# Residual add of the first half moved from the Vector engine into the output projection's PSUM accumulation, with the eviction moved to the Scalar engine

A Trainium2 kernel in raw Bass, reviewed for correctness before it was run.

## The reference

~~~python
import numpy as np
import jax
import jax.numpy as jnp
def _softmax(x, axis=-1):
    return jax.nn.softmax(x, axis=axis)
def _gelu(x):
    return jax.nn.gelu(x, approximate=True)
def _silu(x):
    return jax.nn.silu(x)
def _sigmoid(x):
    return jax.nn.sigmoid(x)
def _layernorm(x, axis=-1, eps=1e-05):
    m = jnp.mean(x, axis=axis, keepdims=True)
    v = jnp.var(x, axis=axis, keepdims=True)
    return (x - m) / jnp.sqrt(v + eps)
def _scatter_add(tgt, idx, src, axis=0):
    return tgt.at[idx].add(src)
def _segment_sum(src, seg, n):
    return jax.ops.segment_sum(src, seg, n)
kernel_name = 'mk_seq_preln_d1_jaxref_r4_b929b8'
def setup_inputs(seed: int=0):
    np.random.seed(seed)
    _w = jnp.asarray
    def _L0_attn_setup():
        import jax, jax.numpy as jnp
        import numpy as np
        DIM = 256
        D_STATE = 16
        D_CONV = 4
        EXPAND = 2
        D_INNER = EXPAND * DIM
        def _mamba_forward(x, W_in, conv_w, conv_b, W_x, W_dt, b_dt, A_log, D, W_out):
            b, seq_len, _ = x.shape
            x_and_res = x @ W_in.T
            xp, res = jnp.split(x_and_res, 2, axis=-1)
            xc = jnp.swapaxes(xp, 1, 2)
            xc = jax.lax.conv_general_dilated(xc, conv_w, window_strides=(1,), padding=[(D_CONV - 1, 0)], dimension_numbers=('NCH', 'OIH', 'NCH'), feature_group_count=D_INNER)
            xc = xc + conv_b[None, :, None]
            xc = jnp.swapaxes(xc, 1, 2)
            xc = jax.nn.silu(xc)
            ssm = xc @ W_x.T
            B = ssm[..., :D_STATE]
            C = ssm[..., D_STATE:2 * D_STATE]
            dt = ssm[..., 2 * D_STATE:]
            dt = jax.nn.softplus(dt @ W_dt.T + b_dt)
            A = -jnp.exp(A_log)
            def step(h, inp):
                xt, dt_t, B_t, C_t = inp
                A_disc = jnp.exp(A[None, None, :] * dt_t[:, :, None])
                h = A_disc * h + dt_t[:, :, None] * B_t[:, None, :] * xt[:, :, None]
                y_t = jnp.einsum('bed,bd->be', h, C_t) + D * xt
                return (h, y_t)
            h0 = jnp.zeros((b, D_INNER, D_STATE), dtype=x.dtype)
            xs = (jnp.swapaxes(xc, 0, 1), jnp.swapaxes(dt, 0, 1), jnp.swapaxes(B, 0, 1), jnp.swapaxes(C, 0, 1))
            _, ys = jax.lax.scan(step, h0, xs)
            y = jnp.swapaxes(ys, 0, 1)
            y = jax.nn.silu(y + res)
            return y @ W_out.T
        key = jax.random.key(seed)
        ks = jax.random.split(key, 9)
        b, seq = (2, 512)
        s = lambda k, shape, fan: jax.random.normal(k, shape, dtype=jnp.float32) * (1.0 / np.sqrt(fan))
        x = jax.random.normal(ks[0], (b, seq, DIM), dtype=jnp.float32)
        W_in = s(ks[1], (2 * D_INNER, DIM), DIM)
        conv_w = s(ks[2], (D_INNER, 1, D_CONV), D_CONV)
        conv_b = jnp.zeros((D_INNER,), dtype=jnp.float32)
        W_x = s(ks[3], (2 * D_STATE + 1, D_INNER), D_INNER)
        W_dt = s(ks[4], (D_INNER, 1), 1)
        b_dt = jnp.zeros((D_INNER,), dtype=jnp.float32)
        A_log = jnp.log(jnp.arange(1, D_STATE + 1, dtype=jnp.float32))
        D = jnp.ones((D_INNER,), dtype=jnp.float32)
        W_out = s(ks[5], (DIM, D_INNER), D_INNER)
        return {'x': x, 'W_in': W_in, 'conv_w': conv_w, 'conv_b': conv_b, 'W_x': W_x, 'W_dt': W_dt, 'b_dt': b_dt, 'A_log': A_log, 'D': D, 'W_out': W_out}
    _L0_attn_in = _L0_attn_setup()
    def _L0_ffn_setup():
        import jax, jax.numpy as jnp
        import numpy as np
        D_IN, D_HID = (256, 1024)
        def _ternary(key, shape):
            return jax.random.randint(key, shape, -1, 2).astype(jnp.float32)
        def _tlin(x, w, s):
            return jnp.einsum('bsi,oi->bso', x, w) * s
        key = jax.random.key(seed)
        ks = jax.random.split(key, 12)
        inv = lambda fan: 1.0 / np.sqrt(fan).astype(np.float32)
        return {'x': jax.random.normal(ks[0], (4, 512, D_IN), dtype=jnp.float32), 'w1_w': _ternary(ks[1], (D_HID, D_IN)), 'w1_s': jax.random.uniform(ks[2], (D_HID,), dtype=jnp.float32) * inv(D_IN), 'w2_w': _ternary(ks[3], (D_HID, D_IN)), 'w2_s': jax.random.uniform(ks[4], (D_HID,), dtype=jnp.float32) * inv(D_IN), 'h1_w': _ternary(ks[5], (D_HID, D_HID)), 'h1_s': jax.random.uniform(ks[6], (D_HID,), dtype=jnp.float32) * inv(D_HID), 'h2_w': _ternary(ks[7], (D_HID, D_HID)), 'h2_s': jax.random.uniform(ks[8], (D_HID,), dtype=jnp.float32) * inv(D_HID), 'w3_w': _ternary(ks[9], (D_IN, D_HID)), 'w3_s': jax.random.uniform(ks[10], (D_IN,), dtype=jnp.float32) * inv(D_HID)}
    _L0_ffn_in = _L0_ffn_setup()
    _d = {'L0_attn_x': _L0_attn_in['x'], 'L0_attn_W_in': _L0_attn_in['W_in'], 'L0_attn_conv_w': _L0_attn_in['conv_w'], 'L0_attn_conv_b': _L0_attn_in['conv_b'], 'L0_attn_W_x': _L0_attn_in['W_x'], 'L0_attn_W_dt': _L0_attn_in['W_dt'], 'L0_attn_b_dt': _L0_attn_in['b_dt'], 'L0_attn_A_log': _L0_attn_in['A_log'], 'L0_attn_D': _L0_attn_in['D'], 'L0_attn_W_out': _L0_attn_in['W_out'], 'L0_ffn_w1_w': _L0_ffn_in['w1_w'], 'L0_ffn_w1_s': _L0_ffn_in['w1_s'], 'L0_ffn_w2_w': _L0_ffn_in['w2_w'], 'L0_ffn_w2_s': _L0_ffn_in['w2_s'], 'L0_ffn_h1_w': _L0_ffn_in['h1_w'], 'L0_ffn_h1_s': _L0_ffn_in['h1_s'], 'L0_ffn_h2_w': _L0_ffn_in['h2_w'], 'L0_ffn_h2_s': _L0_ffn_in['h2_s'], 'L0_ffn_w3_w': _L0_ffn_in['w3_w'], 'L0_ffn_w3_s': _L0_ffn_in['w3_s']}
    _x0 = _d['L0_attn_x']
    _d['L0_attn_x'] = jax.random.normal(jax.random.fold_in(jax.random.key(seed), 1), (4, 2048, 256), dtype=_x0.dtype)
    del _x0
    return _d
def reference(L0_attn_x, L0_attn_W_in, L0_attn_conv_w, L0_attn_conv_b, L0_attn_W_x, L0_attn_W_dt, L0_attn_b_dt, L0_attn_A_log, L0_attn_D, L0_attn_W_out, L0_ffn_w1_w, L0_ffn_w1_s, L0_ffn_w2_w, L0_ffn_w2_s, L0_ffn_h1_w, L0_ffn_h1_s, L0_ffn_h2_w, L0_ffn_h2_s, L0_ffn_w3_w, L0_ffn_w3_s):
    def _L0_attn_ref(x, W_in, conv_w, conv_b, W_x, W_dt, b_dt, A_log, D, W_out):
        import jax, jax.numpy as jnp
        import numpy as np
        DIM = 256
        D_STATE = 16
        D_CONV = 4
        EXPAND = 2
        D_INNER = EXPAND * DIM
        def _mamba_forward(x, W_in, conv_w, conv_b, W_x, W_dt, b_dt, A_log, D, W_out):
            b, seq_len, _ = x.shape
            x_and_res = x @ W_in.T
            xp, res = jnp.split(x_and_res, 2, axis=-1)
            xc = jnp.swapaxes(xp, 1, 2)
            xc = jax.lax.conv_general_dilated(xc, conv_w, window_strides=(1,), padding=[(D_CONV - 1, 0)], dimension_numbers=('NCH', 'OIH', 'NCH'), feature_group_count=D_INNER)
            xc = xc + conv_b[None, :, None]
            xc = jnp.swapaxes(xc, 1, 2)
            xc = jax.nn.silu(xc)
            ssm = xc @ W_x.T
            B = ssm[..., :D_STATE]
            C = ssm[..., D_STATE:2 * D_STATE]
            dt = ssm[..., 2 * D_STATE:]
            dt = jax.nn.softplus(dt @ W_dt.T + b_dt)
            A = -jnp.exp(A_log)
            def step(h, inp):
                xt, dt_t, B_t, C_t = inp
                A_disc = jnp.exp(A[None, None, :] * dt_t[:, :, None])
                h = A_disc * h + dt_t[:, :, None] * B_t[:, None, :] * xt[:, :, None]
                y_t = jnp.einsum('bed,bd->be', h, C_t) + D * xt
                return (h, y_t)
            h0 = jnp.zeros((b, D_INNER, D_STATE), dtype=x.dtype)
            xs = (jnp.swapaxes(xc, 0, 1), jnp.swapaxes(dt, 0, 1), jnp.swapaxes(B, 0, 1), jnp.swapaxes(C, 0, 1))
            _, ys = jax.lax.scan(step, h0, xs)
            y = jnp.swapaxes(ys, 0, 1)
            y = jax.nn.silu(y + res)
            return y @ W_out.T
        return _mamba_forward(x, W_in, conv_w, conv_b, W_x, W_dt, b_dt, A_log, D, W_out)
    def _L0_ffn_ref(x, w1_w, w1_s, w2_w, w2_s, h1_w, h1_s, h2_w, h2_s, w3_w, w3_s):
        import jax, jax.numpy as jnp
        import numpy as np
        D_IN, D_HID = (256, 1024)
        def _ternary(key, shape):
            return jax.random.randint(key, shape, -1, 2).astype(jnp.float32)
        def _tlin(x, w, s):
            return jnp.einsum('bsi,oi->bso', x, w) * s
        h = jax.nn.silu(_tlin(x, w1_w, w1_s)) * _tlin(x, w2_w, w2_s)
        h = jax.nn.gelu(_tlin(h, h1_w, h1_s), approximate=False)
        h = jax.nn.gelu(_tlin(h, h2_w, h2_s), approximate=False)
        return _tlin(h, w3_w, w3_s)
    x = L0_attn_x
    x = x + _L0_attn_ref(_layernorm(x, axis=-1), L0_attn_W_in, L0_attn_conv_w, L0_attn_conv_b, L0_attn_W_x, L0_attn_W_dt, L0_attn_b_dt, L0_attn_A_log, L0_attn_D, L0_attn_W_out)
    x = x + _L0_ffn_ref(_layernorm(x, axis=-1), L0_ffn_w1_w, L0_ffn_w1_s, L0_ffn_w2_w, L0_ffn_w2_s, L0_ffn_h1_w, L0_ffn_h1_s, L0_ffn_h2_w, L0_ffn_h2_s, L0_ffn_w3_w, L0_ffn_w3_s)
    return x
_drawn_inputs = setup_inputs
def setup_inputs(seed=0):
    import zlib
    import numpy as np
    out = dict(_drawn_inputs(seed))
    spreads = {'L0_attn_conv_b': (0.0, 0.1), 'L0_attn_b_dt': (0.0, 0.1), 'L0_attn_D': (1.0, 0.2)}
    factors = {}
    for name, (base, spread) in spreads.items():
        noise = np.random.default_rng([zlib.crc32(name.encode()), seed]).standard_normal(out[name].shape)
        drawn = base * np.exp(spread * noise) if base else spread * noise
        out[name] = jnp.asarray(drawn.astype(out[name].dtype))
    for name, factor in factors.items():
        out[name] = (out[name] * factor).astype(out[name].dtype)
    return out
~~~

## The kernel before

This version passed the check below.

Parts that the change does not touch are left out, as marked.

~~~python
from contextlib import ExitStack
import concourse.bass as bass
from concourse import mybir
F32 = mybir.dt.float32
F32R = mybir.dt.float32r
I32 = mybir.dt.int32
ALU = mybir.AluOpType
ACT = mybir.ActivationFunctionType
P = 128
EPS = 1e-5
LOW = -40.0
HIGH = 40.0
T = 256
NT = T // P
TB = 512
NTB = TB // P
def program(nc, x, w_in, conv_w, conv_b, w_x, w_dt, b_dt, a_log, d_skip, w_out,
            w1, s1, w2, s2, h1, t1, h2, t2, w3, s3, x1_dram, out):
    BATCH, SEQ, DIM = x.shape
    DI = w_out.shape[0]
    TAPS = conv_w.shape[-1]
    NS = a_log.shape[0]
    HID = w1.shape[1]
    KD, ET, KH = DIM // P, DI // P, HID // P
    CHUNKS = BATCH * SEQ // T
    PER_SEQ = SEQ // T
    CB = BATCH * SEQ // TB
    HALO = TAPS - 1
    PIECE = NT * DI
    LOW_MASK = 0xFFF
    FLAG_STEPS = (2 * KD + 2 * KH + KH * DIM // HID) * HID // PIECE + 3
    ROW_B, ROW_C, ROW_DT = 0, 32, 64
# ... lines 33 to 37 left out
    with ExitStack() as ctx:
        def sb(name, shape, dt=F32, where=ctx):
            return where.enter_context(nc.sbuf_tensor(name, shape, dt))
        def sem(name):
            return ctx.enter_context(nc.semaphore(name))
# ... lines 43 to 103 left out
        WIDE = 4
# ... lines 105 to 115 left out
        banks = ctx.enter_context(nc.psum_tensor("banks", [P, 8, 512], F32))
# ... lines 117 to 147 left out
        turn_full = [sem(f"turn_full{n}") for n in range(NT)]
        y_added = [sem(f"y_added{n}") for n in range(NT)]
        pair_full = sem("pair_full")
        pair_taken = sem("pair_taken")
        gm_ready = sem("gm_ready")
        gate_step = sem("gate_step")
        g_ready = sem("g_ready")
        g_turned = sem("g_turned")
        gT_ready = sem("gT_ready")
        y_out_full = sem("y_out_full")
        xres_in = sem("xres_in")
        x1_ready = sem("x1_ready")
        x1_out = sem("x1_out")
        def after(eng, s, value):
            if not (isinstance(value, int) and value <= 0):
                eng.wait_ge(s, value)
        FJ = 10
        F_XN, F_XP, F_CONV, F_SSM, F_DT, F_C, F_ACC = 0, 1, 3, 5, 6, 7, 8
        DVE_AT = dict(stats=5, normalize=11, low=5, silu=7, z=10, dt=11, gate_low=0, x1=14)
        ACT_AT = dict(rstd=12, xn=0, xp=(2, 3), conv=(5, 6), silu=8, ssm=11, soft=13, c=12, acc=(14, 15), gate=5, gT=(8, 10), z=12)
        PE_AT = dict(xn=12, next_xp=15, xp=0, conv=((1, 2), (3, 4)), ssm=8, dt=9, c=9, acc=(10, 11), gT=(6, 7), out=(10, 14))
        POOL_AT = dict(u=15, gate=6)
        B_FIRST = dict(stats=3, rstd=8, normalize=7, turn=10)
        PAIRS = NS // 2
        def first_norm(c):
            return isinstance(c, int) and c < 2
        def last_body(c):
            return isinstance(c, int) and c == CHUNKS - 1
        def front_bank(k):
            return front_banks[k % 2]
        def front_job(c, k):
            return FJ * c + k
        def wait_taken(eng, c, k):
            after(eng, front_taken, front_job(c, k) + 1)
        def bodies(norm, front, scan, post, start, eng):
            def body(c, par, has_norm, has_front, has_post):
                def between(n):
                    if has_post:
                        post(c - 1, 1 - par, n)
                    if has_front:
                        front(c + 1, 1 - par, n)
                    if has_norm:
                        norm(c + 2, par, n)
                scan(c, par, between, has_front)
            for n in range(NS):
                norm(0, 0, n)
            for n in range(NS):
                front(0, 0, n)
            start()
            for n in range(NS):
                norm(1, 1, n)
            body(0, 0, True, True, False)
            body(1, 1, True, True, True)
            with eng.Fori(1, CHUNKS // 2 - 1) as pair:
                body(2 * pair, 0, True, True, True)
                body(2 * pair + 1, 1, True, True, True)
            body(CHUNKS - 2, 0, False, True, True)
            body(CHUNKS - 1, 1, False, False, True)
        def last_post(post, steps=range(NS)):
            for n in steps:
                post(CHUNKS - 1, 1, n)
        def sigmoid(dst, src, ready, value, step, base, act):
            after(act, ready, value)
            nc.scalar.activation(dst, src, ACT.Exp, scale=-1.0).then_inc(step, 1)
            act.wait_ge(step, base + 1)
            nc.scalar.activation(dst, dst, ACT.Ln, bias=1.0).then_inc(step, 1)
            act.wait_ge(step, base + 2)
            nc.scalar.activation(dst, dst, ACT.Exp, scale=-1.0).then_inc(step, 1)
        RING = 6
        J_L1, J_H1 = 0, 2 * KH
        J_T = J_H1 + KH
        J_H2 = J_T + KD
        J_OUT = J_H2 + KH
        BJOBS = J_OUT + NTB // 2
        assert BJOBS % RING == 0
        xb_in = sem("xb_in")
        bn_b_done = sem("bn_b_done")
        stats_b_ready = sem("stats_b_ready")
# ... lines 226 to 248 left out
        SJOBS = 3 * KH + KD
# ... lines 250 to 260 left out
        def pass_a_over(eng):
            eng.wait_ge(x1_out, 16 * CHUNKS)
            eng.wait_ge(carry_ready, NS * CHUNKS)
        def on_flag(eng, pass_b):
            eng.wait_ge(flag_ready, 1)
# ... lines 266 to 286 left out
        def _(sp):
# ... lines 288 to 301 left out
            sp.dma_start(neg_a[:], a_log.rearrange("(o n) -> o n", o=1).to_broadcast([P, NS])).then_inc(weights_in, 16)
            sp.dma_start(w_out_sb[:], w_out.rearrange("(k p) n -> p k n", p=P)).then_inc(weights_in, 16)
            sp.wait_ge(setup, 7)
            w_x_rows = w_x.rearrange("(k p) n -> p k n", p=P)
# ... lines 306 to 309 left out
            def load_res(c, par):
                both(x1_ready, c - 1, xres_in, 16 * c)
                sp.dma_start(x_res[:, par:par + 1], x_rows[:, bass.ds(c, 1)]).then_inc(xres_in, 16)
            def store_x1(c, par):
                both(x1_ready, c + 1, x1_out, 16 * c)
                sp.dma_start(x1_rows[:, bass.ds(c, 1)], x1_sb[:, par:par + 1]).then_inc(x1_out, 16)
            load_x(1, 1)
            load_res(0, 0)
# ... lines 318 to 320 left out
            for k, s in enumerate((s1, s2, t1, t2)):
                sp.dma_start(scales[:, k], s).then_inc(mlp_weights_in, 16)
            sp.dma_start(s3_row[:], s3.rearrange("(o n) -> o n", o=1).to_broadcast([P, DIM])).then_inc(mlp_weights_in, 16)
            load_x(2, 0)
            load_x(3, 1)
# ... lines 326 to 334 left out
            def load_b(c, par):
                both(out_ready, c - 1, xb_in, 16 * c)
                sp.dma_start(xb[:, par:par + 1], x1_rows_b[:, bass.ds(c, 1)]).then_inc(xb_in, 16)
            sp.wait_ge(front_full, FJ * CHUNKS)
            sp.wait_ge(x1_out, 16 * (TB // T))
            load_b(0, 0)
            for c in (CHUNKS - 2, CHUNKS - 1):
# ... lines 342 to 353 left out
        def _(pool):
            nc.gpsimd.memset(w_x_sb[:], 0.0).then_inc(setup, 1)
            nc.gpsimd.memset(ident[:], 1.0).then_inc(setup, 1)
            nc.gpsimd.memset(eps[:], EPS).then_inc(setup, 1)
            nc.gpsimd.memset(keep[:], 1.0).then_inc(setup, 1)
            nc.gpsimd.memset(carry[:], 0.0).then_inc(setup, 1)
            nc.gpsimd.memset(xp[:], 0.0).then_inc(setup, 1)
            nc.gpsimd.memset(decay[:, :, :, 0:1], 0.0).then_inc(setup, 1)
            pool.wait_ge(setup, 7)
            nc.gpsimd.affine_select(out=ident[:], in_=ident[:], compare_op=ALU.is_equal, fill=0.0, base=0,
                                    pattern=[[-1, P]], channel_multiplier=1).then_inc(setup, 1)
            nc.gpsimd.memset(keep[:, 0:CHUNKS:PER_SEQ], 0.0).then_inc(setup, 1)
            pool.wait_ge(setup, 9)
            def front(c, par, n):
                if n == POOL_AT["u"]:
                    pool.wait_ge(dt_ready, c + 1)
                    nc.gpsimd.tensor_tensor(u[:, par], dt[:, par], xc[:], ALU.mult).then_inc(u_ready, 1)
            def scan(c, par, between, more):
                pool.wait_ge(u_ready, c + 1)
                pool.wait_ge(keep_ready, c + 1)
                def carry_out(n):
                    pool.wait_ge(scan_done, NS * c + n + 1)
                    nc.gpsimd.tensor_tensor(carry[:, n, :], h[:, n % 2, :, T],
                                            keep_next[:, par:par + 1].to_broadcast([P, ET]), ALU.mult).then_inc(carry_ready, 1)
                for n in range(NS):
                    if n % 2 == 0:
# ... lines 380 to 387 left out
                carry_out(NS - 1)
            def post(c, par, n):
                if n == POOL_AT["gate"]:
                    pool.wait_ge(gate_step, 3 * c + 3)
# ... lines 392 to 401 left out
        def _(act):
# ... lines 403 to 408 left out
            def take_front(c, k, dst, src):
                act.wait_ge(front_full, front_job(c, k) + 1)
                nc.scalar.activation(dst, src, ACT.Copy).then_inc(front_taken, 1)
            def take_acc(c, par, q):
                after(act, gm_ready, c - 1)
                take_front(c, F_ACC + q, acc[:, par, q], front_bank(F_ACC + q))
            def take_pair(c, k):
                act.wait_ge(pair_full, PAIRS * c + k + 1)
                after(act, ub_ready, NS * c + 2 * k - 2)
                nc.scalar.activation(b_row[:, k % 2], pair_bank.rearrange("p (n t) -> p n t", n=2), ACT.Copy).then_inc(pair_taken, 1)
            def norm(c, par, n):
                if n == ACT_AT["rstd"]:
                    act.wait_ge(stats_ready, c + 1)
                    nc.scalar.activation(log_var[:], mv[:, :, 1], ACT.Ln, bias=eps[:, 0:1]).then_inc(logvar_done, 1)
                    act.wait_ge(logvar_done, c + 1)
                    nc.scalar.activation(rstd[:], log_var[:], ACT.Exp, scale=-0.5).then_inc(rstd_ready, 1)
                    if isinstance(c, int) and c == 0:
                        act.wait_ge(weights_in, 16 * 11)
                        nc.scalar.activation(neg_a[:], neg_a[:], ACT.Exp).then_inc(a_ready, 1)
            def front(c, par, n):
                if n == ACT_AT["xn"]:
                    take_front(c, F_XN, xnT[:].rearrange("p k t -> p (k t)"), front_bank(F_XN))
                if n == ACT_AT["xp"][0]:
                    act.wait_ge(front_full, front_job(c, F_XP) + 1)
                    goes_on = keep[:, 0:1] if isinstance(c, int) and c == 0 else keep_next[:, 1 - par:2 - par]
                    after(act, keep_ready, c)
                    nc.scalar.activation(xp[:, :, 0:HALO], xp[:, :, T:T + HALO], ACT.Copy,
                                         scale=goes_on).then_inc(halo_ready, 1)
                    act.wait_ge(halo_ready, c + 1)
                if n in ACT_AT["xp"]:
                    j = ACT_AT["xp"].index(n)
                    take_front(c, F_XP + j, xp[:, 2 * j:2 * j + 2, HALO:], front_bank(F_XP + j).rearrange("p (e t) -> p e t", e=2))
                if n in ACT_AT["conv"]:
                    j = ACT_AT["conv"].index(n)
                    act.wait_ge(front_full, front_job(c, F_CONV + j) + 1)
                    for i in range(2):
                        e = 2 * j + i
                        last = nc.scalar.activation(xc[:, e], front_bank(F_CONV + j)[:, i * T:(i + 1) * T], ACT.Identity, bias=conv_b_sb[:, e:e + 1])
                    last.then_inc(front_taken, 1)
                if n == ACT_AT["silu"]:
                    sigmoid(sig[:], xc[:], low_ready, c + 1, silu_step, 3 * c, act)
                if n == ACT_AT["ssm"]:
                    take_front(c, F_SSM, ssm[:, par], front_bank(F_SSM)[:, 0:T])
                if n == ACT_AT["z"]:
                    after(act, g_turned, 2 * (c - 1))
                    act.wait_ge(front_full, front_job(c, F_DT) + 1)
                    for e in range(ET):
                        last = nc.scalar.activation(z[:, e], front_bank(F_DT)[:, 0:T], ACT.Identity, scale=w_dt_sb[:, e:e + 1], bias=b_dt_sb[:, e:e + 1])
                    last.then_inc(front_taken, 1)
                if n == ACT_AT["soft"]:
                    act.wait_ge(zmin_ready, c + 1)
                    nc.scalar.activation(soft[:], soft[:], ACT.Exp).then_inc(soft_step, 1)
                    act.wait_ge(soft_step, 2 * c + 1)
                    nc.scalar.activation(soft[:], soft[:], ACT.Ln, bias=1.0).then_inc(soft_step, 1)
                if n == ACT_AT["c"]:
                    take_front(c, F_C, c_tok[:, par], front_bank(F_C)[:, 0:NT * P].rearrange("p (n r) -> p n r", n=NT)[:, :, ROW_C:ROW_C + NS])
                if n in ACT_AT["acc"]:
                    take_acc(c, par, ACT_AT["acc"].index(n))
                if n == 15:
                    take_pair(c, 0)
            def post(c, par, n):
                if n == ACT_AT["gate"]:
                    sigmoid(gsig[:], g[:], gm_ready, c + 1, gate_step, 3 * c, act)
                if n in ACT_AT["gT"]:
                    j = ACT_AT["gT"].index(n)
                    act.wait_ge(g_turned, 2 * c + j + 1)
                    nc.scalar.activation(gT[:, 2 * j:2 * j + 2], post_bank.rearrange("p (e t) -> p e t", e=2), ACT.Copy).then_inc(gT_ready, 1)
            def rstd_of(c):
                act.wait_ge(stats_b_ready, c + 1)
                nc.scalar.activation(log_var_b[:], mv_b[:, :, 1], ACT.Ln, bias=eps[:, 0:1]).then_inc(logvar_b_done, 1)
                act.wait_ge(logvar_b_done, c + 1)
                nc.scalar.activation(rstd_b[:], log_var_b[:], ACT.Exp, scale=-0.5).then_inc(rstd_b_ready, 1)
            def scan(c, par, between, more):
                if isinstance(c, int) and c == 0:
                    act.wait_ge(diag_ready, 1)
                act.wait_ge(dt_ready, c + 1)
                after_setup(carry_ready, NS * (c - 1))
                nc.scalar.activation(keep_next[:, par:par + 1], keep[:, bass.ds(c + 1, 1)], ACT.Copy).then_inc(keep_ready, 1)
                for n in range(NS):
                    if n % 2 == 1:
                        take_pair(c, (n + 1) // 2) if n < NS - 1 else None
                    after(act, scan_done, NS * c + n - 1)
                    after(act, carry_ready, NS * (c - 1) + n + 1)
                    nc.scalar.activation(ub[:, n % 2, :, 0], carry[:, n, :], ACT.Copy)
                    nc.scalar.activation(decay[:, n % 2, :, 1:], dt[:, par], ACT.Exp, scale=neg_a[:, n:n + 1]).then_inc(decay_ready, 1)
                    between(n)
                    if last_body(c) and n == B_FIRST["rstd"]:
                        rstd_of(0)
            bodies(norm, front, scan, post, lambda: None, act)
            last_post(post)
            act.wait_ge(mlp_weights_in, 16 * 10)
            def take(job, dst, func, scale, done):
# ... lines 501 to 505 left out
            def take_wide(job, row, slot, func, scale):
                after(act, rows_split, row - WIDE + 1)
                take(job, wide[:, slot], func, scale, wide_ready)
            def turned_rows(c, par, exact):
                for d in range(KD):
                    if exact:
                        take_wide(turn_job(c, d), split_turn(c, d), wide_turn_slot(par, d), ACT.Copy, 1.0)
                    else:
                        take(turn_job(c, d), whole["xnT_b"][:, d], ACT.Copy, 1.0, xnT_b_ready)
            def high_gated(c, par, o):
                row = split_job(c, o)
                act.wait_ge(wide_ready, row + 1)
                nc.scalar.activation(high["act1"][:, o], wide[:, wide_slot(par, o)], ACT.Copy).then_inc(high_ready, 1)
            def pass_b(exact):
                def body(c, par, more):
# ... lines 521 to 545 left out
                if exact:
                    nc.scalar.activation(rounded["w1"][:], full["w1"][:], ACT.Copy).then_inc(rounded_act, 1)
                turned_rows(0, 0, exact)
                pass_a_over(act)
# ... lines 550 to 552 left out
        def _(dve):
# ... lines 554 to 563 left out
            def norm(c, par, n):
                if n == DVE_AT["stats"]:
# ... lines 566 to 573 left out
                    last.then_inc(stats_ready, 1)
                if n == DVE_AT["normalize"]:
                    dve.wait_ge(rstd_ready, c + 1)
                    for q in range(NT):
                        last = nc.vector.tensor_scalar(xn[:, q], x_sb[:, par, q], mv[:, q, 0:1], rstd[:, q:q + 1],
                                                       ALU.subtract, ALU.mult)
                    last.then_inc(xn_ready, 1)
                    if isinstance(c, int) and c == 0:
                        make_diagonals()
            def front(c, par, n):
                if n == DVE_AT["low"]:
                    wait_taken(dve, c, F_CONV + 1)
                    nc.vector.tensor_scalar(xc[:], xc[:], LOW, None, ALU.max).then_inc(low_ready, 1)
                if n == DVE_AT["silu"]:
                    dve.wait_ge(silu_step, 3 * c + 3)
                    nc.vector.tensor_tensor(xc[:], xc[:], sig[:], ALU.mult).then_inc(xc_ready, 1)
                if n == DVE_AT["z"]:
                    wait_taken(dve, c, F_DT)
                    nc.vector.tensor_scalar(soft[:], z[:], HIGH, None, ALU.min).then_inc(zmin_ready, 1)
                if n == DVE_AT["dt"]:
                    dve.wait_ge(soft_step, 2 * c + 2)
                    nc.vector.tensor_tensor(dt[:, par], z[:], soft[:], ALU.max).then_inc(dt_ready, 1)
            def post(c, par, n):
                if n == DVE_AT["gate_low"]:
                    for q in range(NT):
                        dve.wait_ge(y_added[q], NS * (c + 1))
                    nc.vector.tensor_scalar(g[:], acc[:, par], LOW, None, ALU.max).then_inc(gm_ready, 1)
                if n == DVE_AT["x1"]:
                    dve.wait_ge(y_out_full, c + 1)
                    dve.wait_ge(xres_in, 16 * (c + 1))
                    after(dve, x1_out, 16 * (c - 1))
                    nc.vector.tensor_tensor(x1_sb[:, par].rearrange("p n d -> p (n d)"), post_bank,
                                            x_res[:, par].rearrange("p n d -> p (n d)"), ALU.add).then_inc(x1_ready, 1)
            def stats_b(c, par):
                dve.wait_ge(xb_in, 16 * (c + 1))
                for q in range(NTB):
                    last = nc.vector.bn_stats(bn_b[:, q], xb[:, par, q])
                last.then_inc(bn_b_done, 1)
                dve.wait_ge(setup, 9)
                dve.wait_ge(bn_b_done, c + 1)
                for q in range(NTB):
                    last = nc.vector.bn_aggr(mv_b[:, q], bn_b[:, q])
                last.then_inc(stats_b_ready, 1)
            def normalize_b(c, par):
                dve.wait_ge(rstd_b_ready, c + 1)
                for q in range(NTB):
                    last = nc.vector.tensor_scalar(xn_b[:, q], xb[:, par, q], mv_b[:, q, 0:1], rstd_b[:, q:q + 1],
                                                   ALU.subtract, ALU.mult)
                last.then_inc(xn_b_ready, 1)
            def scan(c, par, between, more):
                def recur(n):
                    dve.wait_ge(decay_ready, NS * c + n + 1)
                    dve.wait_ge(ub_ready, NS * c + n + 1)
                    for q in range(NT):
                        after(dve, turn_full[q], NS * c + n - 1)
                    after(dve, carry_ready, NS * c + n - 1)
                    nc.vector.tensor_tensor_scan(h[:, n % 2].rearrange("p e t -> p (e t)"), decay[:, n % 2].rearrange("p e t -> p (e t)"),
                                                 ub[:, n % 2].rearrange("p e t -> p (e t)"), 0.0, ALU.mult, ALU.add).then_inc(scan_done, 1)
                def add_y(n):
                    for q in range(NT):
                        if n == 0:
                            wait_taken(dve, c, F_ACC + q)
                        dve.wait_ge(turn_full[q], NS * c + n + 1)
                        after(dve, y_added[q], NS * c + n)
                        nc.vector.scalar_tensor_tensor(out=acc[:, par, q], in0=turned[n % 2][q], scalar=c_tok[:, par, q, n:n + 1], in1=acc[:, par, q],
                                                       op0=ALU.mult, op1=ALU.add).then_inc(y_added[q], 1)
                recur(0)
                for n in range(NS):
# ... lines 642 to 649 left out
                    if isinstance(c, int) and c == 1 and n == 1:
                        dve.wait_ge(count_ready, 1)
                        nc.vector.tensor_copy(flag[:], post_bank[0:1, 0:1]).then_inc(flag_ready, 1)
                    if isinstance(c, int) and c == 0 and n >= 2:
                        look_at_weights(2 * (n - 2))
# ... lines 655 to 677 left out
            dve.wait_ge(mlp_weights_in, 16 * 10)
            def gate(c, par, o, exact):
                bank, place, of_bank = ring_job(c, J_L1 + 2 * o + 1)
                dve.wait_ge(silu_b_ready, KH * c + o + 1)
# ... lines 682 to 698 left out
            def split(name, o, row, slot):
                take_high(row, slot, high[name][:, o])
                take_low(row, slot, high[name][:, o], low[name][:, o])
            def split_turned(c, par):
                for d in range(KD):
                    split("xnT_b", d, split_turn(c, d), wide_turn_slot(par, d))
            def low_gated(c, par, o):
                take_low(split_job(c, o), wide_slot(par, o), high["act1"][:, o], low["act1"][:, o])
            def pass_b(exact):
                def body(c, par, more):
                    for o in range(KH):
                        gate(c, par, o, exact)
                        if exact and o >= 1:
                            low_gated(c, par, o - 1)
# ... lines 713 to 717 left out
                        if more and o == 3:
                            normalize_b(c + 1, 1 - par)
                        if exact:
                            split("act2", o, split_job(c, S_H1 + o), wide_slot(par, S_H1 + o))
                    if exact:
                        if more:
                            split_turned(c + 1, 1 - par)
                        for o in range(KH):
                            split("act1", o, split_job(c, S_H2 + o), wide_slot(par, S_H2 + o - (0 if more else KD)))
                    for j in range(NTB // 2):
                        bank, place, of_bank = ring_job(c, J_OUT + j)
                        dve.wait_ge(ring_full, place + 1)
                        nc.vector.tensor_tensor(prod_b[:, 2 * j:2 * j + 2], ring[bank].rearrange("p (n d) -> p n d", n=2),
                                                s3_row[:].rearrange("p (o d) -> p o d", o=1).to_broadcast([P, 2, DIM]),
                                                ALU.mult).then_inc(ring_taken[bank], 1)
                        dve.wait_ge(ring_taken[bank], of_bank + 1)
                    after(dve, out_stored, 16 * (c - 1))
                    nc.vector.tensor_tensor(out_sb[:, par], prod_b[:], xb[:, par], ALU.add).then_inc(out_ready, 1)
                last_post(post, range(DVE_AT["x1"]))
                if exact:
                    for name in ("w2", "h1"):
                        nc.vector.tensor_copy(rounded[name][:], full[name][:]).then_inc(rounded_dve, 1)
                last_post(post, range(DVE_AT["x1"], NS))
                if exact:
                    split_turned(0, 0)
                pass_a_over(dve)
                bodies_b(dve, body)
            on_flag(dve, pass_b)
        @block.tensor
        def _(pe):
            pe.wait_ge(setup, 9)
            def select(row):
                return ident[:, row:row + 1].to_broadcast([P, P])
            def norm(c, par, n):
                if n == PE_AT["xn"]:
                    wait_taken(pe, c, F_XN - 2)
                    pe.wait_ge(xn_ready, c + 1)
                    for q in range(NT):
                        for d in range(KD):
                            last = nc.tensor.transpose(front_bank(F_XN)[:, d * T + q * P:d * T + (q + 1) * P], xn[:, q, d * P:(d + 1) * P], ident[:])
                    last.then_inc(front_full, 1)
                    if isinstance(c, int) and c == 0:
                        pe.wait_ge(weights_in, 16 * 11)
                if n == PE_AT["next_xp"] and not first_norm(c):
                    wait_taken(pe, c, F_XN)
                    project(c, 0)
            def project(c, j):
                wait_taken(pe, c, F_XP + j - 2)
                for i in range(2):
                    e = 2 * j + i
                    for d in range(KD):
                        last = nc.tensor.matmul(front_bank(F_XP + j)[:, i * T:(i + 1) * T], w_in_sb[:, d, e * P:(e + 1) * P], xnT[:, d],
                                                start=(d == 0), stop=(d == KD - 1))
                last.then_inc(front_full, 1)
# ... lines 772 to 801 left out
            def front_work(c, par, job):
                bank = front_bank(job)
                wait_taken(pe, c, job - 2)
                if job == F_SSM:
                    pe.wait_ge(xc_ready, c + 1)
                    for e in range(ET):
                        last = nc.tensor.matmul(bank[:, 0:T], w_x_sb[:, e], xc[:, e], start=(e == 0), stop=(e == ET - 1))
                elif job == F_DT:
                    wait_taken(pe, c, F_SSM)
                    last = nc.tensor.matmul(bank[:, 0:T], select(ROW_DT), ssm[:, par], start=True, stop=True)
                elif job == F_C:
                    for q in range(NT):
                        last = nc.tensor.transpose(bank[:, q * P:(q + 1) * P], ssm[:, par, q * P:(q + 1) * P], ident[:])
                else:
                    q = job - F_ACC
                    for d in range(KD):
                        nc.tensor.matmul(bank, xnT[:, d, q * P:(q + 1) * P], w_in_sb[:, d, DI:2 * DI], start=(d == 0), stop=False)
                    for e in range(ET):
                        last = nc.tensor.matmul(bank[:, e * P:(e + 1) * P], xc[:, e, q * P:(q + 1) * P], d_diag[:, e],
                                                start=False, stop=(e == ET - 1))
                last.then_inc(front_full, 1)
            def post(c, par, n):
                if n in PE_AT["gT"]:
                    j = PE_AT["gT"].index(n)
                    if j == 0:
                        pe.wait_ge(g_ready, c + 1)
                        after(pe, x1_ready, c)
                    else:
                        pe.wait_ge(gT_ready, 2 * c + 1)
                    for i in range(2):
                        e = 2 * j + i
                        for q in range(NT):
                            last = nc.tensor.transpose(post_bank[:, i * T + q * P:i * T + (q + 1) * P], g[:, q, e * P:(e + 1) * P], ident[:])
                    last.then_inc(g_turned, 1)
                if n in PE_AT["out"]:
                    q = PE_AT["out"].index(n)
                    if q == 0:
                        pe.wait_ge(gT_ready, 2 * (c + 1))
                    for e in range(ET):
                        last = nc.tensor.matmul(post_bank[:, q * DIM:(q + 1) * DIM], gT[:, e, q * P:(q + 1) * P], w_out_sb[:, e],
                                                start=(e == 0), stop=(e == ET - 1))
                    if q == NT - 1:
                        last.then_inc(y_out_full, 1)
            def pair_rows(c, par, k):
                after(pe, pair_taken, PAIRS * c + k)
                for j in range(2):
                    last = nc.tensor.matmul(pair_bank[:, j * T:(j + 1) * T], select(ROW_B + 2 * k + j), ssm[:, par], start=True, stop=True)
                last.then_inc(pair_full, 1)
            def free(job):
                bank, place, of_bank = job
                after(pe, ring_taken[bank], of_bank)
                return ring[bank]
            def turn_rows(c):
                pe.wait_ge(xn_b_ready, c + 1)
                for d in range(KD):
                    bank = free(turn_job(c, d))
                    for q in range(NTB):
                        last = nc.tensor.transpose(bank[:, q * P:(q + 1) * P], xn_b[:, q, d * P:(d + 1) * P], ident[:])
                    last.then_inc(ring_full, 1)
            def scan(c, par, between, more):
                if isinstance(c, int) and c == 0:
                    pair_rows(0, 0, 2)
                for n in range(NS):
                    pe.wait_ge(scan_done, NS * c + n + 1)
                    for q in range(NT):
                        after(pe, y_added[q], NS * c + n - 1)
                        for e in range(ET):
                            last = nc.tensor.transpose(turned[n % 2][q][:, e * P:(e + 1) * P], h[:, n % 2, e, 1 + q * P:1 + (q + 1) * P], ident[:])
                        last.then_inc(turn_full[q], 1)
                    between(n)
# ... lines 872 to 881 left out
                if isinstance(c, int) and c == 0:
                    pe.wait_ge(flag_step, FLAG_STEPS)
                    nc.tensor.matmul(post_bank[0:1, 0:1], not_exact[:], ones[:], start=True, stop=True).then_inc(count_ready, 1)
            def start():
                pair_rows(0, 0, 0)
# ... lines 887 to 890 left out
            def pass_b(exact):
# ... lines 892 to 915 left out
                def body(c, par, more):
# ... lines 917 to 921 left out
                    for o in range(KH):
                        for j, weights in enumerate((weights_of("w1"), weights_of("w2"))):
                            bank = free(ring_job(c, J_L1 + 2 * o + j))
                            for d in range(KD):
                                for i, part in enumerate(parts):
                                    last = nc.tensor.matmul(bank, weights[:, d, o * P:(o + 1) * P], part[:, d],
                                                            start=(d + i == 0), stop=(d == KD - 1 and i == len(parts) - 1))
                            last.then_inc(ring_full, 1)
# ... lines 930 to 938 left out
                    parts = parts_of("act1")
                    w3_of = weights_of("w3")
                    if exact and isinstance(c, int) and c == 0:
                        pe.wait_ge(rounded_pool, 2)
                    for half in range(2):
                        for k in range(KH):
                            if half == 0:
                                wait_row(c, k, S_H2, hidden2_ready)
                            for j, bank in enumerate(banks_of):
                                q = 2 * j + half
                                for i, part in enumerate(parts):
                                    last = nc.tensor.matmul(bank[:, half * DIM:(half + 1) * DIM], part[:, k, q * P:(q + 1) * P], w3_of[:, k],
                                                            start=(k + i == 0), stop=(k == KH - 1 and i == len(parts) - 1))
                                if half == 1 and k == KH - 1:
                                    last.then_inc(ring_full, 1)
                if exact:
                    pe.wait_ge(rounded_act, 1)
                    pe.wait_ge(rounded_dve, 1)
                bodies_b(pe, body)
            on_flag(pe, pass_b)
_INS = ["x", "w_in", "conv_w", "conv_b", "w_x", "w_dt", "b_dt", "a_log", "d_skip", "w_out",
        "w1", "s1", "w2", "s2", "h1", "t1", "h2", "t2", "w3", "s3"]
def kernel(**inputs):
    import numpy as np
    import concourse.bacc as bacc
    from concourse.bass_utils import run_bass_kernel_spmd
    a = {k[3:]: np.asarray(v) for k, v in inputs.items()}
    def turn(w):
        return np.ascontiguousarray(w.T)
    def columns(v):
        return np.ascontiguousarray(v.reshape(-1, P).T)
    arrays = {
        "x": a["attn_x"], "w_in": turn(a["attn_W_in"]), "conv_w": a["attn_conv_w"], "conv_b": columns(a["attn_conv_b"]),
        "w_x": turn(a["attn_W_x"]), "w_dt": columns(a["attn_W_dt"]), "b_dt": columns(a["attn_b_dt"]),
        "a_log": a["attn_A_log"], "d_skip": columns(a["attn_D"]), "w_out": turn(a["attn_W_out"]),
        "w1": turn(a["ffn_w1_w"]), "s1": columns(a["ffn_w1_s"]), "w2": turn(a["ffn_w2_w"]), "s2": columns(a["ffn_w2_s"]),
        "h1": turn(a["ffn_h1_w"]), "t1": columns(a["ffn_h1_s"]), "h2": turn(a["ffn_h2_w"]), "t2": columns(a["ffn_h2_s"]),
        "w3": turn(a["ffn_w3_w"]), "s3": a["ffn_w3_s"],
    }
    nc = bacc.Bacc("TRN2", target_bir_lowering=False, num_devices=1)
    args = [nc.dram_tensor(f"in_{k}", arrays[k].shape, mybir.dt.from_np(arrays[k].dtype), kind="ExternalInput").ap() for k in _INS]
    x1 = nc.dram_tensor("x1_scratch", arrays["x"].shape, F32, kind="Internal").ap()
    out = nc.dram_tensor("out", arrays["x"].shape, F32, kind="ExternalOutput").ap()
    program(nc, *args, x1, out)
    r = run_bass_kernel_spmd(nc, [{f"in_{k}": arrays[k] for k in _INS}], core_ids=[0])
    return r.results[0]["out"]
~~~

## The change

The change takes the `x + y` addition of pass A off the Vector engine, which carries the recurrence. The Tensor engine now adds the residual itself, with an identity matmul of `x_res` that closes each output-projection accumulation group. The Scalar engine then copies the finished bank to `x1_sb`. The second output group moves from step 14 to step 12 so that the copy at step 15 finds it ready, and pass B's Tensor stream gains an explicit wait for the last eviction.

~~~diff
--- before.py
+++ after.py
@@ -162,11 +162,11 @@
             if not (isinstance(value, int) and value <= 0):
                 eng.wait_ge(s, value)
         FJ = 10
         F_XN, F_XP, F_CONV, F_SSM, F_DT, F_C, F_ACC = 0, 1, 3, 5, 6, 7, 8
-        DVE_AT = dict(stats=5, normalize=11, low=5, silu=7, z=10, dt=11, gate_low=0, x1=14)
-        ACT_AT = dict(rstd=12, xn=0, xp=(2, 3), conv=(5, 6), silu=8, ssm=11, soft=13, c=12, acc=(14, 15), gate=5, gT=(8, 10), z=12)
-        PE_AT = dict(xn=12, next_xp=15, xp=0, conv=((1, 2), (3, 4)), ssm=8, dt=9, c=9, acc=(10, 11), gT=(6, 7), out=(10, 14))
+        DVE_AT = dict(stats=5, normalize=11, low=5, silu=7, z=10, dt=11, gate_low=0)
+        ACT_AT = dict(x1=15, rstd=12, xn=0, xp=(2, 3), conv=(5, 6), silu=8, ssm=11, soft=13, c=12, acc=(14, 15), gate=5, gT=(8, 10), z=12)
+        PE_AT = dict(xn=12, next_xp=15, xp=0, conv=((1, 2), (3, 4)), ssm=8, dt=9, c=9, acc=(10, 11), gT=(6, 7), out=(10, 12))
         POOL_AT = dict(u=15, gate=6)
         B_FIRST = dict(stats=3, rstd=8, normalize=7, turn=10)
         PAIRS = NS // 2
         def first_norm(c):
@@ -202,10 +202,10 @@
                 body(2 * pair, 0, True, True, True)
                 body(2 * pair + 1, 1, True, True, True)
             body(CHUNKS - 2, 0, False, True, True)
             body(CHUNKS - 1, 1, False, False, True)
-        def last_post(post, steps=range(NS)):
-            for n in steps:
+        def last_post(post):
+            for n in range(NS):
                 post(CHUNKS - 1, 1, n)
         def sigmoid(dst, src, ready, value, step, base, act):
             after(act, ready, value)
             nc.scalar.activation(dst, src, ACT.Exp, scale=-1.0).then_inc(step, 1)
@@ -466,14 +466,20 @@
                     take_acc(c, par, ACT_AT["acc"].index(n))
                 if n == 15:
                     take_pair(c, 0)
             def post(c, par, n):
+                if n == ACT_AT["x1"]:
+                    take_x1(c, par)
                 if n == ACT_AT["gate"]:
                     sigmoid(gsig[:], g[:], gm_ready, c + 1, gate_step, 3 * c, act)
                 if n in ACT_AT["gT"]:
                     j = ACT_AT["gT"].index(n)
                     act.wait_ge(g_turned, 2 * c + j + 1)
                     nc.scalar.activation(gT[:, 2 * j:2 * j + 2], post_bank.rearrange("p (e t) -> p e t", e=2), ACT.Copy).then_inc(gT_ready, 1)
+            def take_x1(c, par):
+                act.wait_ge(y_out_full, c + 1)
+                after(act, x1_out, 16 * (c - 1))
+                nc.scalar.activation(x1_sb[:, par].rearrange("p n d -> p (n d)"), post_bank, ACT.Copy).then_inc(x1_ready, 1)
             def rstd_of(c):
                 act.wait_ge(stats_b_ready, c + 1)
                 nc.scalar.activation(log_var_b[:], mv_b[:, :, 1], ACT.Ln, bias=eps[:, 0:1]).then_inc(logvar_b_done, 1)
                 act.wait_ge(logvar_b_done, c + 1)
@@ -597,14 +603,8 @@
                 if n == DVE_AT["gate_low"]:
                     for q in range(NT):
                         dve.wait_ge(y_added[q], NS * (c + 1))
                     nc.vector.tensor_scalar(g[:], acc[:, par], LOW, None, ALU.max).then_inc(gm_ready, 1)
-                if n == DVE_AT["x1"]:
-                    dve.wait_ge(y_out_full, c + 1)
-                    dve.wait_ge(xres_in, 16 * (c + 1))
-                    after(dve, x1_out, 16 * (c - 1))
-                    nc.vector.tensor_tensor(x1_sb[:, par].rearrange("p n d -> p (n d)"), post_bank,
-                                            x_res[:, par].rearrange("p n d -> p (n d)"), ALU.add).then_inc(x1_ready, 1)
             def stats_b(c, par):
                 dve.wait_ge(xb_in, 16 * (c + 1))
                 for q in range(NTB):
                     last = nc.vector.bn_stats(bn_b[:, q], xb[:, par, q])
@@ -732,13 +732,12 @@
                                                 ALU.mult).then_inc(ring_taken[bank], 1)
                         dve.wait_ge(ring_taken[bank], of_bank + 1)
                     after(dve, out_stored, 16 * (c - 1))
                     nc.vector.tensor_tensor(out_sb[:, par], prod_b[:], xb[:, par], ALU.add).then_inc(out_ready, 1)
-                last_post(post, range(DVE_AT["x1"]))
+                last_post(post)
                 if exact:
                     for name in ("w2", "h1"):
                         nc.vector.tensor_copy(rounded[name][:], full[name][:]).then_inc(rounded_dve, 1)
-                last_post(post, range(DVE_AT["x1"], NS))
                 if exact:
                     split_turned(0, 0)
                 pass_a_over(dve)
                 bodies_b(dve, body)
@@ -836,11 +835,13 @@
                 if n in PE_AT["out"]:
                     q = PE_AT["out"].index(n)
                     if q == 0:
                         pe.wait_ge(gT_ready, 2 * (c + 1))
+                        pe.wait_ge(xres_in, 16 * (c + 1))
                     for e in range(ET):
-                        last = nc.tensor.matmul(post_bank[:, q * DIM:(q + 1) * DIM], gT[:, e, q * P:(q + 1) * P], w_out_sb[:, e],
-                                                start=(e == 0), stop=(e == ET - 1))
+                        nc.tensor.matmul(post_bank[:, q * DIM:(q + 1) * DIM], gT[:, e, q * P:(q + 1) * P], w_out_sb[:, e],
+                                         start=(e == 0), stop=False)
+                    last = nc.tensor.matmul(post_bank[:, q * DIM:(q + 1) * DIM], ident[:], x_res[:, par, q], start=False, stop=True)
                     if q == NT - 1:
                         last.then_inc(y_out_full, 1)
             def pair_rows(c, par, k):
                 after(pe, pair_taken, PAIRS * c + k)
@@ -953,8 +954,9 @@
                                     last.then_inc(ring_full, 1)
                 if exact:
                     pe.wait_ge(rounded_act, 1)
                     pe.wait_ge(rounded_dve, 1)
+                pe.wait_ge(x1_ready, CHUNKS)
                 bodies_b(pe, body)
             on_flag(pe, pass_b)
 _INS = ["x", "w_in", "conv_w", "conv_b", "w_x", "w_dt", "b_dt", "a_log", "d_skip", "w_out",
         "w1", "s1", "w2", "s2", "h1", "t1", "h2", "t2", "w3", "s3"]
~~~

## The check

The check is the build for the chip, then a run in the instruction-level simulator with its race detector on. The run must end, and the outputs must be finite and agree with the reference within bounds. The ways it can end:

A. it passes
B. a data race: two accesses to the same memory (SBUF, PSUM or DRAM) that nothing orders, a PSUM bank conflict among them
C. a semaphore race: a wait that different increments can meet, or an increment or clear that is not ordered with a wait and can change what the wait sees
D. deadlock or hang: instructions wait on each other for ever, whether the build finds the cycle, the simulator stops, or the run times out
E. NaN or inf turns up in an output or on the way
F. wrong values: finite, but they differ from the reference by more than the check allows
G. a read of memory that was never written or still holds another tile's data, or an access out of bounds
H. the build refuses the kernel: no space, an operand or instruction that the hardware rules do not allow, or a check of the builder such as low-precision accumulation
I. the chip stops the program with an error

## The review, before the run

**PSUM accumulation in `post_bank`.** For each `q` the group is `start=(e == 0)`, three more matmuls, then `ident[:]` against `x_res[:, par, q]` with `start=False, stop=True`. All five write the same 256 columns, so the bits set by the first make the last one add. Group `q=0` closes at step 10, before `q=1` starts at step 12. The bank-wide clear by the second `start` therefore removes only bits, from a group that needs no further accumulation. `ident.T @ x_res` is `x_res` with rows unchanged, matching the old `p n d -> p (n d)` addition.

**`x_res`, SP writes and PE reads.**
- PE waits `xres_in >= 16*(c+1)` before the `q=0` group. `load_res` waits for the previous load (`16*c`) before issuing, so partial increments of a later load cannot satisfy this wait.
- Reuse by `load_res(c+2)` waits `x1_ready >= c+1`. That follows the ACT copy, which follows `y_out_full` on the last identity matmul. The `q=0` read is earlier in PE order.

**`post_bank` reuse.** The `q=0` group waits `gT_ready >= 2*(c+1)`, so both ACT reads of the turned `g` are over. ACT reads after `y_out_full >= c+1`. The next chunk's transposes wait `after(pe, x1_ready, c)`. Pass B waits `x1_ready >= CHUNKS`. One increment per chunk comes from ACT alone, so the counts match.

**`x1_sb`.** ACT waits `x1_out >= 16*(c-1)`, meaning the store of chunk c-2 has landed. The store waits `x1_ready >= c+1`.

**Ordering lost on DVE.** DVE no longer waits on `y_out_full`. Its next write of `g` at step 0 must still follow PE's reads of `g` at steps 6 and 7. `add_y` for steps 8 to 15 waits on `turn_full`, which PE raises after those reads, so the order holds, in the last chunk too. `xn` is covered in the same way by steps 13 to 15. In pass B the `rounded` copies already ran before the old x1 step. `split_turned(0, 0)` depends on rows that ACT produces after its `last_post`, hence after x1.

**Deadlock.** This place deserves the least trust, because ACT at step 15 now blocks on PE's step 12.
- PE step 10 needs `gT` from ACT step 10 and `F_DT` taken at ACT step 12. Step 11 needs `F_C` from ACT step 12.
- PE step 12 needs `scan_done` for n=12 (decay from ACT step 12) and `y_added` for n=10. The output group comes before the `norm` transposes, which wait on ACT step 14.
- DVE step 11 waits for ACT steps 12 and 13. None of these needs ACT step 15.
- In the last body, PE's early turn needs DVE step 7 and ACT step 8, both earlier.
- After the loop, ACT runs `last_post` before its pass-B branch, and DVE runs it at the start of `pass_b`. The PE call is not shown. If it keeps the same order, the added wait can be met.
- SP's steady loop is partly unseen. `load_res(c)` needs `x1_ready >= c-1` and the previous load, a body before PE step 10 uses it. A stall would need an odd SP order.

**Build.** `take_x1` is defined after `post` in the same scope but before `bodies` runs. `DVE_AT["x1"]` and the `steps` argument are gone from every shown caller; a hidden caller is the remaining risk. Shapes are 128×128 by 128×256 into half a bank. The declared default dtype is F32, and `ident` already serves as a matmul operand in `select`. The Copy from PSUM repeats an existing form.

**Numerics.** The residual is added in fp32 PSUM. Zeros times finite `x` add nothing, and the loads fill all 128 partitions.

Chances: A 90%, B 3%, C 1%, D 3%, E 0.5%, F 1%, G 0.5%, H 1%, I 0%.

Forecast: A

## The result

The version passed the check.

## An earlier try

An earlier version of this change deadlocked:

~~~text
DeadlockException: Deadlock detected!
simulate(): machine quiescent with 14 timeline(s) still parked — deadlock:
  core 0 I-1263: parked on SemWait { wait: SyncWait { sync_type: semaphore, id: 137, ant_name: Some("y_out_full"), wait_mode: sem_ge_imm, wait_value: Some(1), wait_reg: None }, receive_overhead_ns: 8 }
  core 0 I-1265: parked on DeviceAcquire { device: Engine { engine: Activation, component: WAIT_STAGE }, role: OTHER, parts: DeviceParts { mask: 65535, mode: 0 } }
  core 0 I-13752: parked on SemWait { wait: SyncWait { sync_type: semaphore, id: 139, ant_name: Some("x1_ready"), wait_mode: sem_ge_reg, wait_value: None, wait_reg: Some("SP_tmp_108") }, receive_overhead_ns: 0 }
  core 0 I-13770: parked on SemWait { wait: SyncWait { sync_type: semaphore, id: 125, ant_name: Some("keep_ready"), wait_mode: sem_ge_reg, wait_value: None, wait_reg: Some("Pool_tmp_503") }, receive_overhead_ns: 8 }
  core 0 I-4627: parked on SemWait { wait: SyncWait { sync_type: semaphore, id: 126, ant_name: Some("turn_full0"), wait_mode: sem_ge_imm, wait_value: Some(31), wait_reg: None }, receive_overhead_ns: 11 }
[cut]
~~~

From that version to this one:

~~~diff
--- before.py
+++ after.py
@@ -159,19 +159,19 @@
         x1_ready = sem("x1_ready")
         x1_out = sem("x1_out")
         def after(eng, s, value):
             if not (isinstance(value, int) and value <= 0):
                 eng.wait_ge(s, value)
         FJ = 10
         F_XN, F_XP, F_CONV, F_SSM, F_DT, F_C, F_ACC = 0, 1, 3, 5, 6, 7, 8
         DVE_AT = dict(stats=5, normalize=11, low=5, silu=7, z=10, dt=11, gate_low=0)
         ACT_AT = dict(x1=15, rstd=12, xn=0, xp=(2, 3), conv=(5, 6), silu=8, ssm=11, soft=13, c=12, acc=(14, 15), gate=5, gT=(8, 10), z=12)
-        PE_AT = dict(xn=12, next_xp=15, xp=0, conv=((1, 2), (3, 4)), ssm=8, dt=9, c=9, acc=(10, 11), gT=(6, 7), out=(10, 14))
+        PE_AT = dict(xn=12, next_xp=15, xp=0, conv=((1, 2), (3, 4)), ssm=8, dt=9, c=9, acc=(10, 11), gT=(6, 7), out=(10, 12))
         POOL_AT = dict(u=15, gate=6)
         B_FIRST = dict(stats=3, rstd=8, normalize=7, turn=10)
         PAIRS = NS // 2
         def first_norm(c):
             return isinstance(c, int) and c < 2
         def last_body(c):
             return isinstance(c, int) and c == CHUNKS - 1
         def front_bank(k):
             return front_banks[k % 2]
~~~

## Which parts matter

Each of these was run through the same check:

- the change without its part at lines 840 to 957 (from `for e in range(ET):`) of the kernel before: gave wrong values ("output 0 (4, 2048, 256): relative error 6.073e-01 (under 2e-2 is asked for); farthest at (1, 816, 178): -0.2837986350059509 for 4.774901866912842")

## Why

The pass, one earlier deadlock and one run with a part left out carry this account. The rest is read from the code.

**The new wait on the Scalar engine.** In `between(n)`, `post` runs before `front`, and `front` before `norm`. At step 15 ACT therefore reaches `act.wait_ge(y_out_full, c + 1)` before its second `take_acc` and before `take_pair(c, 0)`. In the kernel before, the Vector engine held this wait, and ACT's step-15 work was not behind it.

The earlier try put PE's second output group at step 14, and the printed difference to the passing version is `out=(10, 14)` against `out=(10, 12)`. That one number separates deadlock from pass. The log fits:
- `y_out_full` with wait value 1 is `c + 1` for chunk 0, so ACT stood in body 1 at step 15.
- `turn_full0` with wait value 31 is `NS*c + n + 1` with `c=1`, `n=14`, so DVE stood at `add_y(14)` of body 1.

PE's step-14 transposes for `q=0` were thus not done. In PE's code they come before `between(14)`, where the `y_out_full` increment then stood. ACT waited for PE, which had not got that far. The printed part of the log does not show PE's own wait, and lines 872 to 881 are left out. It may have been something that ACT produces at step 15 after the copy. One candidate is `pair_taken`, raised by `take_pair(c, 0)`; this is inference.

With step 12, the second group is issued before that step's `norm`. Its visible needs are:
- `gT` from ACT step 10
- `scan_done` for n=12
- `y_added` up to `add_y(10)`
- the PE work ahead of it, with `F_DT` and `F_C` taken at ACT step 12
- `xres_in`, raised by SP's load, whose steady loop is partly left out

As far as the printed lines show, none of these needs ACT step 15 of the same body.

**The residual in PSUM.** `start=(e == 0)` opens each group, the three other `e` products use `stop=False`, and `ident[:]` against `x_res[:, par, q]` closes with `start=False, stop=True`. Leaving out the part at lines 840 to 957 gave a relative error of 6.073e-01, which fits an `x1` without its residual, since ACT only copies. On a chip, `start=True` on the identity matmul would have overwritten the projection; not run. Group 0 closes before group 1 starts. By the Trainium skill's page on PSUM, the second `start` clears only bits, so group 0's data stays.

**`x_res`.** PE, the new reader, waits `pe.wait_ge(xres_in, 16 * (c + 1))`. Reuse waits on `x1_ready`, which ACT raises after `y_out_full`, hence after both identity matmuls. Without PE's wait nothing shown would order load and read; not run.

**`post_bank` and `x1_sb`.** PE's next transposes wait `after(pe, x1_ready, c)`, and ACT waits `after(act, x1_out, 16 * (c - 1))`. One increment per chunk makes `CHUNKS` reachable for pass B's new wait.

**Order lost on DVE.** DVE no longer waits on `y_out_full`. Its `turn_full` waits in `add_y` for steps 8 to 15 still place the next write of `g` after PE's reads at steps 6 and 7.

**Not settled.** The left-out range appears to cover both the identity matmul and `pe.wait_ge(x1_ready, CHUNKS)`. The run ended in wrong values and not in a race report, so on the branch that ran the check did not need that wait; for the other branch it does not show whether the wait is needed. The hidden lines that assign pass B's ring banks would be needed for that.

## On a chip

Nothing shown ran on a chip. By the Trainium skill's page on PSUM, a second `start` clears bits but not data on trn2, as measured, so group 0's half should survive there. How exactly an fp32 identity matmul reproduces `x_res` on silicon is settled by nothing shown.

## The review in hindsight

The forecast was right. The deciding step was naming "ACT at step 15 now blocks on PE's step 12" as the place of least trust. It then listed what PE step 12 needs and found that "None of these needs ACT step 15". The earlier try shows that this was indeed the dangerous place: with the second group at step 14 the same wait never ended.

The point that "The output group comes before the `norm` transposes" was also sound, since it used the order inside `between`.

The review did not test how far the output group could slip before the wait closed a cycle. The diff's move from 14 to 12 invited that question, though the wait that held PE before its step-14 transposes cannot be read with certainty from the printed lines. It also took the pass-B wait as part of `post_bank` reuse without the ring's bank list, which is left out.

## What to carry to other kernels

When a wait moves to another in-order engine, list what that engine does after the wait, and check that the awaited producer needs none of it. Two steps of slack in a static schedule can separate a pass from a deadlock, as `out=(10, 14)` and `out=(10, 12)` did here. When an add is folded into a PSUM group, check that only the first matmul has `start`, that the earlier group in the bank is closed, and that the new reader has taken over the load's wait.
